# A change to a kernel

A Trainium2 kernel in raw Bass. Each change is traced through the code before it is run; then its result is given, and at the end why.

## The inputs

From the reference program:

~~~python
kernel_name = 'mk_cond_seq_d1_seqx_r2_a1fec1'
~~~

The reference program's inputs, by name, type and shape:

~~~text
x: float32 [32, 128, 512]
cond_1024: float32 [32, 512]
mask_BxSxSx11_ik0: int32 [32, 128, 128, 11]
L0_cond_W_self: float32 [512, 1024]
L0_cond_b_self: float32 [512]
L0_cond_w_bias: float32 [11]
L0_cond_b_bias: float32 []
L0_cond_Wq: float32 [2, 512, 512]
L0_cond_bq: float32 [2, 512]
L0_cond_Wk: float32 [2, 512, 512]
L0_cond_bk: float32 [2, 512]
L0_cond_Wout: float32 [2, 16, 32, 512]
L0_cond_bout: float32 [2, 512]
~~~

## The kernel

This version passes the check below.

~~~python
from contextlib import ExitStack
import numpy as np
import concourse.bass as bass
from concourse import mybir
F32 = mybir.dt.float32
F32R = mybir.dt.float32r
I32 = mybir.dt.int32
ALU = mybir.AluOpType
ACT = mybir.ActivationFunctionType
AX_X = mybir.AxisListType.X
P = 128
NEG = -9000000000000000.0
def cond_gat_kernel(nc, xkT, xrT, xT, condT, member, adj, WvT, WqqT, b_self, w_bias, b_bias, WqT, bq, WkT, bk,
                    WoT, bout, v_dram, out):
    B, _, FC, N = xT.shape
    F = FC * P
    G, _, _, GB, R = xrT.shape
    L = w_bias.shape[1]
    M = N - R
    MP, DH, D = 32, 32, 2
    HP = F // (2 * DH)
    NB = N // 32
    TOK, REST, KT = GB * N, GB * R, B * M
    KH = KT // 2
    BH = B // 2
    KB = KT // P
    SCALE = float(1.0 / np.sqrt(DH))
    assert HP == 2 * FC and KT % P == 0 and 4 * MP == P and KH <= 512
    with ExitStack() as ctx:
        def sb(name, shape, dt=F32, where=ctx):
            return where.enter_context(nc.sbuf_tensor(name, shape, dt))
        def sem(name):
            return ctx.enter_context(nc.semaphore(name))
        wv_hi, wv_lo = sb("wv_hi", [P, FC, F], F32R), sb("wv_lo", [P, FC, F], F32R)
        kT = sb("kT", [P, HP, KT])
        sf_kv = sb("sf_kv", [P, FC, KT])
        cvec = sb("cvec", [P, F], F32R)
        onehot = sb("onehot", [P, KT], F32R)
        ones = sb("ones", [P, P])
        ind = sb("ind", [P, B])
        cond_sb = sb("cond_sb", [P, FC, P])
        bself_c, bq_c, bk_c = sb("bself_c", [P, FC]), sb("bq_c", [P, HP]), sb("bk_c", [P, HP])
        wb_r, bb_r = sb("wb_r", [P, L]), sb("bb_r", [P, 1])
        x_raw = sb("x_raw", [P, 2, FC, 2 * R])
        x_hi, x_lo = sb("x_hi", [P, FC, REST], F32R), sb("x_lo", [P, FC, REST], F32R)
        x_pair = sb("x_pair", [P, 2 * KH])
        x_sum = sb("x_sum", [P, REST])
        adj_sb = sb("adj_sb", [P, NB * M, L], I32)
        count = sb("count", [P, NB * M])
        comb_c = [sb(f"comb_c{k}", [P, NB * M]) for k in range(2)]
        comb = [sb(f"comb{k}", [P, GB, NB * M]) for k in range(2)]
        t_red = [sb(f"t_red{k}", [P, HP * NB]) for k in range(3)]
        with ExitStack() as first:
            xk_hi, xk_lo = sb("xk_hi", [P, FC, KT], F32R, first), sb("xk_lo", [P, FC, KT], F32R, first)
            xk_raw = sb("xk_raw", [P, FC, KT], F32, first)
        wq_hi, wq_lo = sb("wq_hi", [P, FC, 2 * F], F32R), sb("wq_lo", [P, FC, 2 * F], F32R)
        with ExitStack() as first:
            wo_hi = [sb(f"wo_hi{d}", [P, FC, F], F32R, first) for d in range(D)]
            wo_lo = [sb(f"wo_lo{d}", [P, FC, F], F32R, first) for d in range(D)]
        sf_hi, sf_lo = sb("sf_hi", [P, FC, GB, N], F32R), sb("sf_lo", [P, FC, GB, N], F32R)
        sf = [sb(f"sf{k}", [P, FC, GB, N]) for k in range(2)]
        with ExitStack() as first:
            kv_hi, kv_lo = sb("kv_hi", [P, FC, KT], F32R, first), sb("kv_lo", [P, FC, KT], F32R, first)
        qT = sb("qT", [P, HP, TOK])
        x_res = sb("x_res", [P, 2, FC, N])
        with ExitStack() as first:
            wk_hi, wk_lo = sb("wk_hi", [P, FC, 2 * F], F32R, first), sb("wk_lo", [P, FC, 2 * F], F32R, first)
        k_bd = sb("k_bd", [P, HP, GB, P])
        v_bd = sb("v_bd", [P, GB, HP, 2 * DH])
        with ExitStack() as first:
            v_out = [sb(f"v_out{k}", [P, 2 * F], F32, first)[:, 0:F] for k in range(2)]
        wT = [sb(f"wT{k}", [P, HP, N]) for k in range(2)]
        SLOTS = 10
        with ExitStack() as first:
            stage = [sb(f"stage{k}", [P, F], F32, first) for k in range(SLOTS)]
        s = [sb(f"s{k}", [P, HP * NB, 32]) for k in range(3)]
        w = [sb(f"w{k}", [P, HP * NB, 32]) for k in range(2)]
        psum = ctx.enter_context(nc.psum_tensor("psum", [P, 8, 512], F32))
        bank = [psum[:, k, :] for k in range(8)]
        aff = [psum[:, 3:5, :], psum[:, 5:7, :]]
        out_ps = bank[7]
        stage_full = [sem(f"stage_full{k}") for k in range(SLOTS)]
        xk_full = [sem(f"xk_full{c}") for c in range(FC + 1)]
        cond_full, small_full, bout_full = sem("cond_full"), sem("small_full"), sem("bout_full")
        raw_full = [sem(f"raw_full{k}") for k in range(2)]
        adj_full, comb_full = sem("adj_full"), [sem(f"comb_full{k}") for k in range(2)]
        v_out_free = [sem(f"v_out_free{k}") for k in range(2)]
        v_full = sem("v_full")
        xres_full = [sem(f"xres_full{k}") for k in range(2)]
        stored = [sem(f"stored{k}") for k in range(2)]
        ones_ready, onehot_zeroed = sem("ones_ready"), sem("onehot_zeroed")
        k_zeroed, v_zeroed, w_zeroed, w_preset = sem("k_zeroed"), sem("v_zeroed"), sem("w_zeroed"), sem("w_preset")
        w_rounded, w_split = sem("w_rounded"), sem("w_split")
        xk_rounded, xk_split = sem("xk_rounded"), sem("xk_split")
        xk_paired, xk_summed, kv_sums_done, kv_onehot = sem("xk_paired"), sem("xk_summed"), sem("kv_sums_done"), sem("kv_onehot")
        cond_done, cond_rounded, cond_split = sem("cond_done"), sem("cond_rounded"), sem("cond_split")
        bk_scaled = sem("bk_scaled")
        kv_mm, kv_kept, kv_rounded, kv_split = sem("kv_mm"), sem("kv_kept"), sem("kv_rounded"), sem("kv_split")
        key_mm, key_kept = sem("key_mm"), sem("key_kept")
        val_mm, val_kept = sem("val_mm"), sem("val_kept")
        x_rounded, x_split, x_paired, x_summed = sem("x_rounded"), sem("x_split"), sem("x_paired"), sem("x_summed")
        sums_done, onehot_done = sem("sums_done"), sem("onehot_done")
        sf_mm, sf_kept, sf_rounded, sf_split, kv_filled = sem("sf_mm"), sem("sf_kept"), sem("sf_rounded"), sem("sf_split"), sem("kv_filled")
        q_mm, q_kept = sem("q_mm"), sem("q_kept")
        kbd_done = sem("kbd_done")
        adj_step, comb_done = sem("adj_step"), sem("comb_done")
        aff_done, s_done, s_added, s_maxed, s_shifted, s_exped = (sem("aff_done"), sem("s_done"), sem("s_added"),
                                                                  sem("s_maxed"), sem("s_shifted"), sem("s_exped"))
        s_summed, s_inverted, w_done, wt_done = sem("s_summed"), sem("s_inverted"), sem("w_done"), sem("wt_done")
        pv_done, sf_added, result_done = sem("pv_done"), sem("sf_added"), sem("result_done")
        SMALLS = 6
        NKV, NKEY, NVAL = 2 * FC, 2 * HP, D * KB
        WV, WQQ, WK, WO, WQ = 0, 4, 8, 16, 24
        LOADS = 32
        def split_index(load):
            return load if load < WQQ else load - FC
        def key_unit(i):
            pair, k = divmod(i, 4)
            return 2 * pair + k % 2, k // 2
        def early_bank(u):
            return u % 6
        def early_freed(u):
            if u < NKV:
                return kv_rounded, u + 1
            if u < NKV + NKEY:
                return key_kept, u - NKV + 1
            return val_kept, u - NKV - NKEY + 1
        MAIN = [("sum", 0, 0)]
        for g in range(G):
            MAIN += [("self", g, o) for o in range(FC)] + [("query", g, o) for o in range(HP - 1)]
            MAIN += [("sum", g + 1, 0)] * (g + 1 < G) + [("query", g, HP - 1)]
        def main_bank(u):
            return bank[MAIN.index(u) % 3]
        def main_freed(u):
            kind, g, o = u
            if kind == "sum":
                return onehot_done, g + 1
            if kind == "self":
                return sf_rounded, g * FC + o + 1
            return q_kept, g * HP + o + 1
        block = ctx.enter_context(nc.Block())
        @block.sync
        def _(sp):
            def load_weight(i):
                slot = i % SLOTS
                if i >= SLOTS:
                    old = i - SLOTS
                    if WQQ <= old < WK:
                        sp.wait_ge(cond_done, 1)
                    else:
                        sp.wait_ge(w_split, split_index(old) + 1)
                if i < WQQ:
                    src = WvT[i * P:(i + 1) * P, :]
                elif i < WK:
                    src = WqqT[(i - WQQ) * P:(i - WQQ + 1) * P, :]
                elif i < WO:
                    half, c = divmod(i - WK, FC)
                    src = WkT[c * P:(c + 1) * P, half * F:(half + 1) * F]
                elif i < WQ:
                    d, c = divmod(i - WO, FC)
                    src = WoT[d, c * P:(c + 1) * P, :]
                else:
                    half, c = divmod(i - WQ, FC)
                    src = WqT[c * P:(c + 1) * P, half * F:(half + 1) * F]
                sp.dma_start(stage[slot][:], src).then_inc(stage_full[slot], 16)
            def load_raw(g, h):
                if g > 0:
                    sp.wait_ge(x_split, (g - 1) * 2 + h + 1)
                    sp.wait_ge(x_paired, (g - 1) * 2 + h + 1)
                sp.dma_start(x_raw[:, h].rearrange("p c (b r) -> p c b r", b=2),
                             xrT[g, :, :, 2 * h:2 * h + 2, :]).then_inc(raw_full[h], 16)
            def load_adj(g, k):
                if g * 2 + k > 0:
                    sp.wait_ge(adj_step, (g * 2 + k - 1) * 5 + 3)
                sp.dma_start(adj_sb[:].rearrange("p a l -> p (a l)"), adj[g, k]).then_inc(adj_full, 16)
            def spread_comb(g, k):
                sp.wait_ge(comb_done, g * 2 + k + 1)
                if g > 1:
                    sp.wait_ge(s_added, (g - 1) * GB)
                for d in range(D):
                    for b2 in range(2):
                        for e in range(2):
                            dst, src = (2 * d + e) * MP, (2 * d + b2) * MP
                            sp.dma_start(comb[g % 2][dst:dst + MP, 2 * k + b2, :], comb_c[k][src:src + MP, :]
                                         ).then_inc(comb_full[g % 2], 16)
            def load_values(g):
                if g > 0:
                    sp.wait_ge(pv_done, g * GB)
                for d in range(D):
                    for e in range(2):
                        row = (2 * d + e) * MP
                        for b in range(GB):
                            at = (g * GB + b) * M
                            sp.dma_start(v_bd[row:row + M, b, :, e * DH:(e + 1) * DH],
                                         v_dram[at:at + M, d, :].rearrange("m (h f) -> m h f", h=HP)
                                         [:, :, e * DH:(e + 1) * DH]).then_inc(v_full, 16)
            def load_res(g, b):
                i = g * GB + b
                if i >= 2:
                    sp.wait_ge(stored[b % 2], i // 2 * 16)
                sp.dma_start(x_res[:, b % 2], xT[i]).then_inc(xres_full[b % 2], 16)
            def store(g, b):
                i = g * GB + b
                sp.wait_ge(result_done, i + 1)
                sp.dma_start(out[i], x_res[:, b % 2]).then_inc(stored[b % 2], 16)
            for c in range(FC):
                sp.dma_start(xk_raw[:, c, 0:KH], xkT[0, :, c, :]).then_inc(xk_full[c], 16)
                load_weight(WV + c)
            sp.dma_start(cond_sb[:], condT.rearrange("(c p) b -> p c b", p=P)).then_inc(cond_full, 16)
            for c in range(FC):
                load_weight(WQQ + c)
            sp.dma_start(xk_raw[:, :, KH:KT], xkT[1]).then_inc(xk_full[FC], 16)
            sp.dma_start(ind[:], member).then_inc(small_full, 16)
            sp.dma_start(bself_c[:], b_self).then_inc(small_full, 16)
            sp.dma_start(bq_c[:], bq).then_inc(small_full, 16)
            sp.dma_start(bk_c[:], bk).then_inc(small_full, 16)
            sp.dma_start(wb_r[:], w_bias.partition_broadcast(P)).then_inc(small_full, 16)
            sp.dma_start(bb_r[:], b_bias.partition_broadcast(P)).then_inc(small_full, 16)
            for i in range(WK, WO):
                load_weight(i)
            load_adj(0, 0)
            load_raw(0, 0)
            load_raw(0, 1)
            for i in range(WO, WO + FC):
                load_weight(i)
            load_adj(0, 1)
            spread_comb(0, 0)
            for i in range(WO + FC, LOADS):
                load_weight(i)
            spread_comb(0, 1)
            load_raw(1, 0)
            load_raw(1, 1)
            for i in range(NVAL):
                d, r = divmod(i, KB)
                sp.wait_ge(val_kept, i + 1)
                sp.dma_start(v_dram[r * P:(r + 1) * P, d, :], v_out[i % 2]).then_inc(v_out_free[i % 2], 16)
            load_res(0, 0)
            load_res(0, 1)
            sp.wait_ge(v_zeroed, 1)
            for d in range(D):
                for e in range(2):
                    row = (2 * d + e) * MP + M
                    sp.dma_start(v_bd[row:row + 1, :, :, e * DH:(e + 1) * DH].rearrange("o b h g -> o (b h) g"),
                                 bout[d, e:e + 1]).then_inc(bout_full, 16)
            for k in range(2):
                sp.wait_ge(v_out_free[k], 16 * (NVAL // 2))
            load_values(0)
            for g in range(G):
                if g > 0:
                    load_res(g, 0)
                    load_res(g, 1)
                if g + 1 < G:
                    load_adj(g + 1, 0)
                store(g, 0)
                load_res(g, 2)
                if g + 1 < G:
                    spread_comb(g + 1, 0)
                    load_adj(g + 1, 1)
                store(g, 1)
                load_res(g, 3)
                if g + 2 < G:
                    load_raw(g + 2, 0)
                    load_raw(g + 2, 1)
                if g + 1 < G:
                    spread_comb(g + 1, 1)
                    load_values(g + 1)
                store(g, 2)
                store(g, 3)
            for k in range(2):
                sp.wait_ge(stored[k], 16 * G * GB // 2)
        @block.tensor
        def _(pe):
            def three_pass(ps, a_hi, a_lo, b_hi, b_lo, ready=None, close=True):
                for c in range(FC):
                    if ready is not None:
                        ready(c)
                    nc.tensor.matmul(ps, a_hi(c), b_hi(c), start=(c == 0), stop=False)
                    nc.tensor.matmul(ps, a_hi(c), b_lo(c), start=False, stop=False)
                    mm = nc.tensor.matmul(ps, a_lo(c), b_hi(c), start=False, stop=(close and c == FC - 1))
                return mm
            def early(u):
                if u >= 6:
                    pe.wait_ge(*early_freed(u - 6))
                return bank[early_bank(u)]
            def kv_main(h, o, ready=None):
                cols, toks = slice(o * P, (o + 1) * P), slice(h * KH, (h + 1) * KH)
                three_pass(early(h * FC + o)[:, 0:KH], lambda c: wv_hi[:, c, cols], lambda c: wv_lo[:, c, cols],
                           lambda c: xk_hi[:, c, toks], lambda c: xk_lo[:, c, toks], ready, close=False)
            def kv_cond(h, o):
                if o == 0:
                    pe.wait_ge(cond_split, 1)
                    pe.wait_ge(kv_onehot, h + 1)
                nc.tensor.matmul(bank[early_bank(h * FC + o)][:, 0:KH], cvec[:, o * P:(o + 1) * P],
                                 onehot[:, h * KH:(h + 1) * KH], start=False, stop=True).then_inc(kv_mm, 1)
            def kv_sums(h):
                pe.wait_ge(xk_summed, h + 1)
                if h == 0:
                    pe.wait_ge(ones_ready, 1)
                else:
                    pe.wait_ge(kv_onehot, 1)
                nc.tensor.matmul(bank[6][:, 0:KH], ones[:], x_pair[:, 0:KH], start=True, stop=True
                                 ).then_inc(kv_sums_done, 1)
            def split_of(load):
                return lambda c: pe.wait_ge(w_split, split_index(load) + c + 1)
            def first_ready(c):
                pe.wait_ge(xk_split, c + 1)
                pe.wait_ge(w_split, split_index(WV) + c + 1)
            kv_main(0, 0, first_ready)
            kv_main(0, 1)
            kv_main(0, 2)
            kv_sums(0)
            pe.wait_ge(cond_full, 16)
            for c in range(FC):
                pe.wait_ge(stage_full[WQQ + c], 16)
                mm = nc.tensor.matmul(bank[7], cond_sb[:, c, :], stage[WQQ + c][:], start=(c == 0), stop=(c == FC - 1))
            mm.then_inc(cond_done, 1)
            kv_main(0, 3)
            for o in range(FC):
                kv_cond(0, o)
            pe.wait_ge(xk_split, FC + 1)
            kv_main(1, 0)
            kv_main(1, 1)
            kv_sums(1)
            kv_cond(1, 0)
            kv_cond(1, 1)
            kv_main(1, 2)
            kv_cond(1, 2)
            kv_main(1, 3)
            kv_cond(1, 3)
            for i in range(NKEY):
                hp, h = key_unit(i)
                cols, toks = slice(hp * P, (hp + 1) * P), slice(h * KH, (h + 1) * KH)
                if i in (0, 2):
                    pe.wait_ge(kv_split, (h + 1) * FC)
                three_pass(early(NKV + i)[:, 0:KH], lambda c: wk_hi[:, c, cols], lambda c: wk_lo[:, c, cols],
                           lambda c: kv_hi[:, c, toks], lambda c: kv_lo[:, c, toks],
                           split_of(WK + hp // FC * FC) if h == 0 and hp % FC == 0 else None).then_inc(key_mm, 1)
            for i in range(NVAL):
                d, r = divmod(i, KB)
                toks = slice(r * P, (r + 1) * P)
                three_pass(early(NKV + NKEY + i), lambda c: kv_hi[:, c, toks], lambda c: kv_lo[:, c, toks],
                           lambda c: wo_hi[d][:, c, :], lambda c: wo_lo[d][:, c, :],
                           split_of(WO + d * FC) if r == 0 else None).then_inc(val_mm, 1)
            def fresh(u):
                i = MAIN.index(u)
                if i >= 3:
                    pe.wait_ge(*main_freed(MAIN[i - 3]))
                else:
                    last = max(v for v in range(NKV + NKEY + NVAL) if early_bank(v) == i)
                    pe.wait_ge(*early_freed(last))
                return main_bank(u)
            def sums(g):
                ps = fresh(("sum", g, 0))
                pe.wait_ge(x_summed, (g + 1) * 2)
                nc.tensor.matmul(ps[:, 0:REST], ones[:], x_sum[:], start=True, stop=True).then_inc(sums_done, 1)
            def self_features(g, o):
                ps = fresh(("self", g, o))[:, 0:REST]
                cols = slice(o * P, (o + 1) * P)
                if o == 0:
                    pe.wait_ge(x_split, (g + 1) * 2)
                three_pass(ps, lambda c: wv_hi[:, c, cols], lambda c: wv_lo[:, c, cols],
                           lambda c: x_hi[:, c, :], lambda c: x_lo[:, c, :], close=False)
                if o == 0:
                    pe.wait_ge(onehot_done, g + 1)
                nc.tensor.matmul(ps, cvec[:, cols], onehot[:, 0:REST], start=False, stop=True).then_inc(sf_mm, 1)
            def queries(g, o):
                ps = fresh(("query", g, o))
                cols = slice(o * P, (o + 1) * P)
                if o == 0:
                    pe.wait_ge(sf_split, (g + 1) * FC)
                three_pass(ps, lambda c: wq_hi[:, c, cols], lambda c: wq_lo[:, c, cols],
                           lambda c: sf_hi[:, c].rearrange("p b n -> p (b n)"),
                           lambda c: sf_lo[:, c].rearrange("p b n -> p (b n)"),
                           split_of(WQ + o // FC * FC) if g == 0 and o % FC == 0 else None).then_inc(q_mm, 1)
            def scores(g, b):
                i = g * GB + b
                if b == 0:
                    pe.wait_ge(kbd_done, (g + 1) * 4)
                    pe.wait_ge(q_kept, (g + 1) * HP)
                if i >= 2:
                    pe.wait_ge(s_done, i - 1)
                else:
                    pe.wait_ge(val_kept, NVAL)
                for hp in range(HP):
                    mm = nc.tensor.matmul(aff[b % 2][:, hp // 4, hp % 4 * N:(hp % 4 + 1) * N], k_bd[:, hp, b, :],
                                          qT[:, hp, b * N:(b + 1) * N], start=True, stop=True)
                mm.then_inc(aff_done, 1)
            def attend(g, b):
                i = g * GB + b
                pe.wait_ge(wt_done, i + 1)
                if b == 0:
                    pe.wait_ge(v_full, (g + 1) * 16 * 4 * GB)
                    if g == 0:
                        pe.wait_ge(bout_full, 64)
                if i > 0:
                    pe.wait_ge(sf_added, i)
                for hp in range(HP):
                    rows = slice(hp % 2 * 2 * DH, (hp % 2 + 1) * 2 * DH)
                    mm = nc.tensor.matmul(out_ps[rows, hp // 2 * N:(hp // 2 + 1) * N], v_bd[:, b, hp, :],
                                          wT[i % 2][:, hp, :], start=True, stop=True)
                mm.then_inc(pv_done, 1)
            sums(0)
            for o in range(FC):
                self_features(0, o)
            for o in range(HP - 1):
                queries(0, o)
            sums(1)
            queries(0, HP - 1)
            for g in range(G):
                n = g + 1
                if n == G:
                    for b in range(GB):
                        scores(g, b)
                    for b in range(GB):
                        attend(g, b)
                    break
                for b in range(GB):
                    self_features(n, b)
                    scores(g, b)
                queries(n, 0)
                attend(g, 0)
                queries(n, 1)
                queries(n, 2)
                attend(g, 1)
                queries(n, 3)
                queries(n, 4)
                attend(g, 2)
                queries(n, 5)
                queries(n, 6)
                attend(g, 3)
                if n + 1 < G:
                    sums(n + 1)
                queries(n, 7)
        @block.scalar
        def _(act):
            def round_weight(i):
                act.wait_ge(stage_full[i % SLOTS], (i // SLOTS + 1) * 16)
                nc.scalar.activation(weight_hi(i), stage[i % SLOTS][:], ACT.Copy).then_inc(w_rounded, 1)
            def weight_hi(i):
                if i < WQQ:
                    return wv_hi[:, i, :]
                if i < WO:
                    half, c = divmod(i - WK, FC)
                    return wk_hi[:, c, half * F:(half + 1) * F]
                if i < WQ:
                    return wo_hi[(i - WO) // FC][:, (i - WO) % FC, :]
                half, c = divmod(i - WQ, FC)
                return wq_hi[:, c, half * F:(half + 1) * F]
            def kv_out(u):
                h, o = divmod(u, FC)
                toks = slice(h * KH, (h + 1) * KH)
                act.wait_ge(kv_mm, u + 1)
                ps = bank[early_bank(u)][:, 0:KH]
                nc.scalar.activation(sf_kv[:, o, toks], ps, ACT.Identity, bias=bself_c[:, o:o + 1]).then_inc(kv_kept, 1)
                nc.scalar.activation(kv_hi[:, o, toks], ps, ACT.Identity, bias=bself_c[:, o:o + 1]).then_inc(kv_rounded, 1)
            def key_out(i):
                hp, h = key_unit(i)
                act.wait_ge(key_mm, i + 1)
                nc.scalar.activation(kT[:, hp, h * KH:(h + 1) * KH], bank[early_bank(NKV + i)][:, 0:KH], ACT.Identity,
                                     bias=bk_c[:, hp:hp + 1], scale=SCALE).then_inc(key_kept, 1)
            def value_out(i):
                act.wait_ge(val_mm, i + 1)
                if i >= 2:
                    act.wait_ge(v_out_free[i % 2], i // 2 * 16)
                nc.scalar.activation(v_out[i % 2], bank[early_bank(NKV + NKEY + i)], ACT.Copy).then_inc(val_kept, 1)
            def round_x(g, h):
                act.wait_ge(raw_full[h], (g + 1) * 16)
                if g > 0:
                    act.wait_ge(sf_mm, g * FC)
                nc.scalar.activation(x_hi[:, :, h * 2 * R:(h + 1) * 2 * R], x_raw[:, h], ACT.Copy).then_inc(x_rounded, 1)
            def fill_kv(g):
                src = sf_kv[:, :, g * GB * M:(g + 1) * GB * M].rearrange("p c (b m) -> p c b m", b=GB)
                if g == 0:
                    act.wait_ge(val_mm, NVAL)
                else:
                    act.wait_ge(q_mm, g * HP)
                if g > 1:
                    act.wait_ge(result_done, (g - 1) * GB)
                nc.scalar.activation(sf[g % 2][:, :, :, 0:M], src, ACT.Copy).then_inc(kv_filled, 1)
                nc.scalar.activation(sf_hi[:, :, :, 0:M], src, ACT.Copy).then_inc(kv_filled, 1)
            def self_out(g, o):
                act.wait_ge(sf_mm, g * FC + o + 1)
                ps = main_bank(("self", g, o))[:, 0:REST].rearrange("p (b r) -> p b r", b=GB)
                nc.scalar.activation(sf[g % 2][:, o, :, M:N], ps, ACT.Identity, bias=bself_c[:, o:o + 1]).then_inc(sf_kept, 1)
                nc.scalar.activation(sf_hi[:, o, :, M:N], ps, ACT.Identity, bias=bself_c[:, o:o + 1]).then_inc(sf_rounded, 1)
            def query_out(g, o):
                act.wait_ge(q_mm, g * HP + o + 1)
                if o == 0 and g > 0:
                    act.wait_ge(aff_done, g * GB)
                nc.scalar.activation(qT[:, o, :], main_bank(("query", g, o)), ACT.Identity, bias=bq_c[:, o:o + 1]
                                     ).then_inc(q_kept, 1)
            def place_keys(g):
                if g == 0:
                    act.wait_ge(k_zeroed, 1)
                else:
                    act.wait_ge(aff_done, g * GB)
                for j in range(4):
                    rows = slice(j * MP, (j + 1) * MP)
                    nc.scalar.activation(k_bd[rows, :, :, j * MP:j * MP + M],
                                         kT[rows, :, g * GB * M:(g + 1) * GB * M].rearrange("p h (b m) -> p h b m", b=GB),
                                         ACT.Copy).then_inc(kbd_done, 1)
            def exponent(g, b):
                i = g * GB + b
                act.wait_ge(s_shifted, i + 1)
                nc.scalar.activation(s[i % 3][:, :, 0:M], s[i % 3][:, :, 0:M], ACT.Exp).then_inc(s_exped, 1)
            for c in range(FC):
                act.wait_ge(xk_full[c], 16)
                nc.scalar.activation(xk_hi[:, c, 0:KH], xk_raw[:, c, 0:KH], ACT.Copy).then_inc(xk_rounded, 1)
                round_weight(WV + c)
            act.wait_ge(xk_full[FC], 16)
            nc.scalar.activation(xk_hi[:, :, KH:KT], xk_raw[:, :, KH:KT], ACT.Copy).then_inc(xk_rounded, 1)
            round_weight(WK)
            round_weight(WK + 1)
            act.wait_ge(cond_done, 1)
            nc.scalar.activation(cvec[:], bank[7], ACT.Copy).then_inc(cond_rounded, 1)
            round_weight(WK + 2)
            round_weight(WK + 3)
            act.wait_ge(small_full, 16 * SMALLS)
            for u in range(FC):
                kv_out(u)
            round_weight(WK + 4)
            for u in range(FC, NKV):
                kv_out(u)
                if u < NKV - 1:
                    round_weight(WK + 5 + u - FC)
            act.wait_ge(bk_scaled, 1)
            for i in range(NKEY):
                key_out(i)
                if i % 2 == 0:
                    round_weight(WO + i // 2)
            round_x(0, 0)
            round_x(0, 1)
            for i in range(NVAL):
                value_out(i)
                if i < 8:
                    round_weight(WQ + i)
            place_keys(0)
            fill_kv(0)
            for o in range(FC):
                self_out(0, o)
            query_out(0, 0)
            query_out(0, 1)
            round_x(1, 0)
            query_out(0, 2)
            query_out(0, 3)
            round_x(1, 1)
            for o in range(4, HP):
                query_out(0, o)
            for g in range(G):
                n = g + 1
                if n == G:
                    for b in range(GB):
                        exponent(g, b)
                    break
                fill_kv(n)
                self_out(n, 0)
                self_out(n, 1)
                exponent(g, 0)
                self_out(n, 2)
                exponent(g, 1)
                self_out(n, 3)
                exponent(g, 2)
                place_keys(n)
                query_out(n, 0)
                query_out(n, 1)
                exponent(g, 3)
                query_out(n, 2)
                query_out(n, 3)
                if n + 1 < G:
                    round_x(n + 1, 0)
                query_out(n, 4)
                query_out(n, 5)
                if n + 1 < G:
                    round_x(n + 1, 1)
                query_out(n, 6)
                query_out(n, 7)
        @block.vector
        def _(dve):
            def split_weight(i):
                j = split_index(i)
                dve.wait_ge(w_rounded, j + 1)
                if i < WQQ:
                    lo, hi = wv_lo[:, i, :], wv_hi[:, i, :]
                elif i < WO:
                    half, c = divmod(i - WK, FC)
                    lo, hi = wk_lo[:, c, half * F:(half + 1) * F], wk_hi[:, c, half * F:(half + 1) * F]
                elif i < WQ:
                    lo, hi = wo_lo[(i - WO) // FC][:, (i - WO) % FC, :], wo_hi[(i - WO) // FC][:, (i - WO) % FC, :]
                else:
                    half, c = divmod(i - WQ, FC)
                    lo, hi = wq_lo[:, c, half * F:(half + 1) * F], wq_hi[:, c, half * F:(half + 1) * F]
                nc.vector.tensor_tensor(lo, stage[i % SLOTS][:], hi.bitcast(F32), ALU.subtract).then_inc(w_split, 1)
            def kv_mark(h):
                dve.wait_ge(kv_sums_done, h + 1)
                if h == 0:
                    dve.wait_ge(small_full, 16 * SMALLS)
                nc.vector.scalar_tensor_tensor(
                    out=onehot[:, h * KH:(h + 1) * KH].rearrange("p (b m) -> p b m", m=M),
                    in0=bank[6][:, 0:KH].rearrange("p (b m) -> p b m", m=M), scalar=0.0,
                    in1=ind[:, h * BH:(h + 1) * BH].unsqueeze(2).broadcast_to([P, BH, M]),
                    op0=ALU.not_equal, op1=ALU.mult).then_inc(kv_onehot, 1)
            def kv_low(u):
                h, o = divmod(u, FC)
                toks = slice(h * KH, (h + 1) * KH)
                dve.wait_ge(kv_rounded, u + 1)
                dve.wait_ge(kv_kept, u + 1)
                nc.vector.tensor_tensor(kv_lo[:, o, toks], sf_kv[:, o, toks], kv_hi[:, o, toks].bitcast(F32),
                                        ALU.subtract).then_inc(kv_split, 1)
            def combine(g, k):
                i = g * 2 + k
                if i >= 2:
                    dve.wait_ge(comb_full[(g - 1) % 2], ((g - 1) // 2 * 16 + (k + 1) * 8) * 16)
                dve.wait_ge(adj_full, (i + 1) * 16)
                nc.vector.tensor_reduce(count[:], adj_sb[:], AX_X, ALU.add).then_inc(adj_step, 1)
                dve.wait_ge(adj_step, i * 5 + 1)
                nc.vector.tensor_tensor(adj_sb[:].bitcast(F32), adj_sb[:],
                                        wb_r[:].unsqueeze(1).broadcast_to([P, NB * M, L]), ALU.mult).then_inc(adj_step, 1)
                dve.wait_ge(adj_step, i * 5 + 2)
                nc.vector.tensor_reduce(comb_c[k][:], adj_sb[:].bitcast(F32), AX_X, ALU.add).then_inc(adj_step, 1)
                nc.vector.tensor_scalar(count[:], count[:], 0.0, NEG, ALU.is_le, ALU.mult).then_inc(adj_step, 1)
                dve.wait_ge(adj_step, i * 5 + 4)
                nc.vector.scalar_tensor_tensor(out=comb_c[k][:], in0=comb_c[k][:], scalar=bb_r[:, 0:1], in1=count[:],
                                               op0=ALU.add, op1=ALU.add).then_inc(comb_done, 1)
                dve.wait_ge(comb_done, i + 1)
                dve.nop().then_inc(adj_step, 1)
            def mark(g):
                dve.wait_ge(sums_done, g + 1)
                if g > 0:
                    dve.wait_ge(sf_mm, g * FC)
                else:
                    dve.wait_ge(kv_mm, NKV)
                nc.vector.scalar_tensor_tensor(
                    out=onehot[:, 0:REST].rearrange("p (b r) -> p b r", b=GB),
                    in0=main_bank(("sum", g, 0))[:, 0:REST].rearrange("p (b r) -> p b r", b=GB), scalar=0.0,
                    in1=ind[:, g * GB:(g + 1) * GB].unsqueeze(2).broadcast_to([P, GB, R]),
                    op0=ALU.not_equal, op1=ALU.mult).then_inc(onehot_done, 1)
            def self_low(g, o):
                dve.wait_ge(sf_rounded, g * FC + o + 1)
                dve.wait_ge(kv_filled, (g + 1) * 2)
                nc.vector.tensor_tensor(sf_lo[:, o], sf[g % 2][:, o], sf_hi[:, o].bitcast(F32), ALU.subtract
                                        ).then_inc(sf_split, 1)
            def turn_scores(g, b):
                i = g * GB + b
                dve.wait_ge(aff_done, i + 1)
                if i >= 3:
                    dve.wait_ge(w_done, i - 2)
                else:
                    dve.wait_ge(w_split, LOADS - FC)
                nc.vector.transpose(s[i % 3][:].rearrange("p a m -> p (a m)"), aff[b % 2].rearrange("p a n -> p (a n)")
                                    ).then_inc(s_done, 1)
            def top(g, b):
                i = g * GB + b
                dve.wait_ge(s_added, i + 1)
                nc.vector.tensor_reduce(t_red[i % 3][:], s[i % 3][:, :, 0:M], AX_X, ALU.max).then_inc(s_maxed, 1)
            def total(g, b):
                i = g * GB + b
                dve.wait_ge(s_exped, i + 1)
                nc.vector.tensor_reduce(t_red[i % 3][:], s[i % 3][:, :, 0:M], AX_X, ALU.add).then_inc(s_summed, 1)
                dve.wait_ge(s_summed, i + 1)
                nc.vector.reciprocal(t_red[i % 3][:], t_red[i % 3][:]).then_inc(s_inverted, 1)
            def turn_weights(g, b):
                i = g * GB + b
                dve.wait_ge(w_done, i + 1)
                if i >= 2:
                    dve.wait_ge(pv_done, i - 1)
                else:
                    dve.wait_ge(v_out_free[i], 16 * (NVAL // 2))
                nc.vector.transpose(wT[i % 2][:].rearrange("p h n -> p (h n)"), w[i % 2][:].rearrange("p a m -> p (a m)")
                                    ).then_inc(wt_done, 1)
            def result(g, b):
                i = g * GB + b
                dve.wait_ge(pv_done, i + 1)
                own = sf[g % 2][:, :, b, :]
                nc.vector.tensor_tensor(own, out_ps.rearrange("p (c n) -> p c n", c=FC), own, ALU.add).then_inc(sf_added, 1)
                dve.wait_ge(sf_added, i + 1)
                dve.wait_ge(xres_full[b % 2], (i // 2 + 1) * 16)
                slot = x_res[:, b % 2]
                nc.vector.scalar_tensor_tensor(out=slot, in0=own, scalar=0.0, in1=slot, op0=ALU.max, op1=ALU.add
                                               ).then_inc(result_done, 1)
            for c in range(FC):
                split_weight(WV + c)
            dve.wait_ge(small_full, 16 * SMALLS)
            nc.vector.tensor_scalar(bk_c[:], bk_c[:], SCALE, None, ALU.mult).then_inc(bk_scaled, 1)
            kv_mark(0)
            dve.wait_ge(cond_rounded, 1)
            nc.vector.tensor_tensor(cvec[B:2 * B, :], bank[7][B:2 * B, :], cvec[B:2 * B, :].bitcast(F32), ALU.subtract
                                    ).then_inc(cond_split, 1)
            for c in range(FC):
                split_weight(WK + c)
            for u in range(FC):
                kv_low(u)
            kv_mark(1)
            split_weight(WK + 4)
            for u in range(FC, NKV):
                kv_low(u)
                if u < NKV - 1:
                    split_weight(WK + 5 + u - FC)
            for i in range(FC):
                split_weight(WO + i)
            combine(0, 0)
            for i in range(FC, 2 * FC):
                split_weight(WO + i)
            combine(0, 1)
            for i in range(8):
                split_weight(WQ + i)
            mark(0)
            for o in range(FC):
                self_low(0, o)
            mark(1)
            for g in range(G):
                n = g + 1
                if n == G:
                    turn_scores(g, 0)
                    turn_scores(g, 1)
                    top(g, 0)
                    top(g, 1)
                    total(g, 0)
                    turn_scores(g, 2)
                    total(g, 1)
                    top(g, 2)
                    turn_weights(g, 0)
                    turn_scores(g, 3)
                    turn_weights(g, 1)
                    total(g, 2)
                    top(g, 3)
                    result(g, 0)
                    turn_weights(g, 2)
                    result(g, 1)
                    total(g, 3)
                    result(g, 2)
                    turn_weights(g, 3)
                    result(g, 3)
                    break
                self_low(n, 0)
                turn_scores(g, 0)
                top(g, 0)
                self_low(n, 1)
                turn_scores(g, 1)
                total(g, 0)
                top(g, 1)
                self_low(n, 2)
                turn_scores(g, 2)
                turn_weights(g, 0)
                total(g, 1)
                top(g, 2)
                self_low(n, 3)
                turn_scores(g, 3)
                turn_weights(g, 1)
                total(g, 2)
                top(g, 3)
                result(g, 0)
                turn_weights(g, 2)
                combine(n, 0)
                total(g, 3)
                result(g, 1)
                turn_weights(g, 3)
                result(g, 2)
                combine(n, 1)
                result(g, 3)
                if n + 1 < G:
                    mark(n + 1)
        @block.gpsimd
        def _(pool):
            def x_low(g, h):
                cols = slice(h * 2 * R, (h + 1) * 2 * R)
                pool.wait_ge(x_rounded, g * 2 + h + 1)
                nc.gpsimd.tensor_tensor(x_lo[:, :, cols], x_raw[:, h], x_hi[:, :, cols].bitcast(F32), ALU.subtract
                                        ).then_inc(x_split, 1)
                pair = x_pair[:, 0:4 * R].rearrange("p (c t) -> p c t", c=2)
                i = g * 2 + h
                if i > 0:
                    pool.wait_ge(x_summed, i)
                else:
                    pool.wait_ge(kv_sums_done, 2)
                nc.gpsimd.tensor_tensor(pair, x_raw[:, h, 0:2], x_raw[:, h, 2:4], ALU.add).then_inc(x_paired, 1)
                pool.wait_ge(x_paired, i + 1)
                if g > 0:
                    pool.wait_ge(sums_done, g)
                nc.gpsimd.tensor_tensor(x_sum[:, cols], pair[:, 0], pair[:, 1], ALU.add).then_inc(x_summed, 1)
            def add_comb(g, b):
                i = g * GB + b
                pool.wait_ge(s_done, i + 1)
                if b == 0:
                    pool.wait_ge(comb_full[g % 2], (g // 2 + 1) * 16 * 16)
                view = s[i % 3][:, :, 0:M].rearrange("p (h q) m -> p h q m", h=HP)
                nc.gpsimd.tensor_tensor(
                    view, view,
                    comb[g % 2][:, b, :].rearrange("p (q m) -> p q m", q=NB).unsqueeze(1).broadcast_to([P, HP, NB, M]),
                    ALU.add).then_inc(s_added, 1)
            def shift(g, b):
                i = g * GB + b
                pool.wait_ge(s_maxed, i + 1)
                nc.gpsimd.tensor_tensor(s[i % 3][:, :, 0:M], s[i % 3][:, :, 0:M],
                                        t_red[i % 3][:].unsqueeze(2).broadcast_to([P, HP * NB, M]),
                                        ALU.subtract).then_inc(s_shifted, 1)
            def normalise(g, b):
                i = g * GB + b
                pool.wait_ge(s_inverted, i + 1)
                if i >= 2:
                    pool.wait_ge(wt_done, i - 1)
                nc.gpsimd.tensor_tensor(w[i % 2][:, :, 0:M], s[i % 3][:, :, 0:M],
                                        t_red[i % 3][:].unsqueeze(2).broadcast_to([P, HP * NB, M]),
                                        ALU.mult).then_inc(w_done, 1)
            nc.gpsimd.memset(ones[:], 1.0).then_inc(ones_ready, 1)
            for c in range(FC):
                pool.wait_ge(xk_rounded, c + 1)
                nc.gpsimd.tensor_tensor(xk_lo[:, c, 0:KH], xk_raw[:, c, 0:KH], xk_hi[:, c, 0:KH].bitcast(F32),
                                        ALU.subtract).then_inc(xk_split, 1)
            pair = x_pair[:].rearrange("p (c t) -> p c t", c=2)
            for h in range(2):
                cols = slice(h * KH, (h + 1) * KH)
                if h == 1:
                    pool.wait_ge(xk_rounded, FC + 1)
                    nc.gpsimd.tensor_tensor(xk_lo[:, :, cols], xk_raw[:, :, cols], xk_hi[:, :, cols].bitcast(F32),
                                            ALU.subtract).then_inc(xk_split, 1)
                    pool.wait_ge(kv_sums_done, 1)
                nc.gpsimd.tensor_tensor(pair, xk_raw[:, 0:2, cols], xk_raw[:, 2:4, cols], ALU.add).then_inc(xk_paired, 1)
                pool.wait_ge(xk_paired, h + 1)
                nc.gpsimd.tensor_tensor(pair[:, 0], pair[:, 0], pair[:, 1], ALU.add).then_inc(xk_summed, 1)
            x_low(0, 0)
            x_low(0, 1)
            pool.wait_ge(key_mm, NKEY)
            nc.gpsimd.memset(k_bd[:], 0.0).then_inc(k_zeroed, 1)
            nc.gpsimd.memset(v_bd[:], 0.0).then_inc(v_zeroed, 1)
            pool.wait_ge(w_split, LOADS - FC)
            for k in range(2):
                nc.gpsimd.memset(w[k][:], 0.0).then_inc(w_zeroed, 1)
            pool.wait_ge(w_zeroed, 2)
            for k in range(2):
                nc.gpsimd.memset(w[k][:, :, M:M + 1], 1.0).then_inc(w_preset, 1)
            pool.wait_ge(w_preset, 2)
            x_low(1, 0)
            x_low(1, 1)
            for g in range(G):
                n = g + 1
                add_comb(g, 0)
                shift(g, 0)
                add_comb(g, 1)
                normalise(g, 0)
                shift(g, 1)
                add_comb(g, 2)
                normalise(g, 1)
                shift(g, 2)
                add_comb(g, 3)
                normalise(g, 2)
                shift(g, 3)
                normalise(g, 3)
                if n + 1 < G:
                    x_low(n + 1, 0)
                    x_low(n + 1, 1)
_GROUPS = 8
def kernel(**inputs):
    import numpy as _np
    import concourse.bacc as _bacc
    from concourse import mybir as _mybir
    from concourse.bass_utils import run_bass_kernel_spmd as _run
    x = _np.asarray(inputs["x"])
    cond = _np.asarray(inputs["cond_1024"])
    adj = _np.asarray(inputs["mask_BxSxSx11_ik0"])
    W_self = _np.asarray(inputs["L0_cond_W_self"])
    b_self = _np.asarray(inputs["L0_cond_b_self"])
    w_bias = _np.asarray(inputs["L0_cond_w_bias"])
    b_bias = _np.asarray(inputs["L0_cond_b_bias"])
    Wq, bq = _np.asarray(inputs["L0_cond_Wq"]), _np.asarray(inputs["L0_cond_bq"])
    Wk, bk = _np.asarray(inputs["L0_cond_Wk"]), _np.asarray(inputs["L0_cond_bk"])
    Wout, bout = _np.asarray(inputs["L0_cond_Wout"]), _np.asarray(inputs["L0_cond_bout"])
    B, N, F = x.shape
    G, GB, M = _GROUPS, B // _GROUPS, 20
    D, L = Wq.shape[0], adj.shape[-1]
    FC, HP = F // 128, F // 64
    xT = x.reshape(B, N, FC, 128).transpose(0, 3, 2, 1)
    xk = x[:, :M].reshape(2, B // 2 * M, FC, 128).transpose(0, 3, 2, 1)
    xr = x[:, M:].reshape(G, GB, N - M, FC, 128).transpose(0, 4, 3, 1, 2)
    both = _np.stack([adj[:, :, :M, :], adj[:, :M, :, :].transpose(0, 2, 1, 3)], axis=1)
    both = both.reshape(G, 2, 2, D, N // 32, 32, M, L).transpose(0, 1, 3, 2, 5, 4, 6, 7)
    both = both.reshape(G, 2, 128, N // 32 * M * L)
    def by_pair(a):
        return a.reshape(D, HP, 2, 32).transpose(0, 2, 3, 1).reshape(128, HP)
    def pair_columns(a):
        return a.reshape(D, HP, 2, 32, F).transpose(4, 1, 0, 2, 3).reshape(F, D * F)
    member = _np.zeros((128, B), _np.float32)
    for _i in range(B):
        member[_i, _i] = member[B + _i, _i] = 1.0
    cond4 = _np.zeros((F, 128), _np.float32)
    cond4[:, :B] = cond.T
    cond4[:, B:2 * B] = cond.T
    bout2 = bout.reshape(D, 1, HP, 2, 32).transpose(0, 3, 1, 2, 4)
    bout2 = _np.broadcast_to(bout2, (D, 2, GB, HP, 32)).reshape(D, 2, GB * HP, 32)
    named = {
        "xkT": xk, "xrT": xr, "xT": xT, "condT": cond4, "member": member, "adj": both,
        "WvT": W_self[:, :F].T, "WqqT": W_self[:, F:].T,
        "b_self": b_self.reshape(FC, 128).T, "w_bias": w_bias.reshape(1, L), "b_bias": b_bias.reshape(1, 1),
        "WqT": pair_columns(Wq), "bq": by_pair(bq), "WkT": pair_columns(Wk), "bk": by_pair(bk),
        "WoT": Wout.reshape(D, F, F).transpose(0, 2, 1),
        "bout": bout2,
    }
    nc = _bacc.Bacc("TRN2", target_bir_lowering=False, num_devices=1, dynamic_dma_scratch_size=1024)
    arrays, args = {}, []
    for name, a in named.items():
        a = _np.ascontiguousarray(a)
        arrays[f"in_{name}_dram"] = a
        args.append(nc.dram_tensor(f"in_{name}_dram", a.shape, _mybir.dt.from_np(a.dtype), kind="ExternalInput").ap())
    args.append(nc.dram_tensor("v_dram", (B * M, D, F), _mybir.dt.float32, kind="Internal").ap())
    args.append(nc.dram_tensor("out_dram", xT.shape, _mybir.dt.float32, kind="ExternalOutput").ap())
    cond_gat_kernel(nc, *args)
    r = _run(nc, [arrays], core_ids=[0])
    return _np.ascontiguousarray(r.results[0]["out_dram"].transpose(0, 3, 2, 1)).reshape(B, N, F)
~~~

## The check

Each version is built for the chip and then run in the instruction-level simulator with its race detector on. The run must end, and the outputs must be finite and agree with the reference within bounds. A version can fail by a data race, a semaphore race, a deadlock, NaN or inf, wrong values, a read of memory that it has not written, or a refusal by the build. The simulator fills memory that was never written with NaN and refuses most reads of bytes that still belong to an earlier tile.

## Change 1, to the kernel above

~~~diff
--- before.py
+++ after.py
@@ -36,7 +36,7 @@
         sf_kv = sb("sf_kv", [P, FC, KT])
         cvec = sb("cvec", [P, F], F32R)
         onehot = sb("onehot", [P, KT], F32R)
-        ones = sb("ones", [P, P])
+        ones = sb("ones", [P, P], F32R)
         ind = sb("ind", [P, B])
         cond_sb = sb("cond_sb", [P, FC, P])
         bself_c, bq_c, bk_c = sb("bself_c", [P, FC]), sb("bq_c", [P, HP]), sb("bk_c", [P, HP])
@@ -44,7 +44,6 @@
         x_raw = sb("x_raw", [P, 2, FC, 2 * R])
         x_hi, x_lo = sb("x_hi", [P, FC, REST], F32R), sb("x_lo", [P, FC, REST], F32R)
         x_pair = sb("x_pair", [P, 2 * KH])
-        x_sum = sb("x_sum", [P, REST])
         adj_sb = sb("adj_sb", [P, NB * M, L], I32)
         count = sb("count", [P, NB * M])
         comb_c = [sb(f"comb_c{k}", [P, NB * M]) for k in range(2)]
@@ -98,7 +97,7 @@
         kv_mm, kv_kept, kv_rounded, kv_split = sem("kv_mm"), sem("kv_kept"), sem("kv_rounded"), sem("kv_split")
         key_mm, key_kept = sem("key_mm"), sem("key_kept")
         val_mm, val_kept = sem("val_mm"), sem("val_kept")
-        x_rounded, x_split, x_paired, x_summed = sem("x_rounded"), sem("x_split"), sem("x_paired"), sem("x_summed")
+        x_rounded, x_split = sem("x_rounded"), sem("x_split")
         sums_done, onehot_done = sem("sums_done"), sem("onehot_done")
         sf_mm, sf_kept, sf_rounded, sf_split, kv_filled = sem("sf_mm"), sem("sf_kept"), sem("sf_rounded"), sem("sf_split"), sem("kv_filled")
         q_mm, q_kept = sem("q_mm"), sem("q_kept")
@@ -127,8 +126,8 @@
             return val_kept, u - NKV - NKEY + 1
         MAIN = [("sum", 0, 0)]
         for g in range(G):
-            MAIN += [("self", g, o) for o in range(FC)] + [("query", g, o) for o in range(HP - 1)]
-            MAIN += [("sum", g + 1, 0)] * (g + 1 < G) + [("query", g, HP - 1)]
+            MAIN += [("self", g, o) for o in range(FC)] + [("query", g, o) for o in range(HP)]
+            MAIN += [("sum", g + 1, 0)] * (g + 1 < G)
         def main_bank(u):
             return bank[MAIN.index(u) % 3]
         def main_freed(u):
@@ -166,7 +165,6 @@
             def load_raw(g, h):
                 if g > 0:
                     sp.wait_ge(x_split, (g - 1) * 2 + h + 1)
-                    sp.wait_ge(x_paired, (g - 1) * 2 + h + 1)
                 sp.dma_start(x_raw[:, h].rearrange("p c (b r) -> p c b r", b=2),
                              xrT[g, :, :, 2 * h:2 * h + 2, :]).then_inc(raw_full[h], 16)
             def load_adj(g, k):
@@ -298,7 +296,7 @@
                     pe.wait_ge(ones_ready, 1)
                 else:
                     pe.wait_ge(kv_onehot, 1)
-                nc.tensor.matmul(bank[6][:, 0:KH], ones[:], x_pair[:, 0:KH], start=True, stop=True
+                nc.tensor.matmul(bank[6][:, 0:KH], ones[:].bitcast(F32), x_pair[:, 0:KH], start=True, stop=True
                                  ).then_inc(kv_sums_done, 1)
             def split_of(load):
                 return lambda c: pe.wait_ge(w_split, split_index(load) + c + 1)
@@ -351,8 +349,11 @@
                 return main_bank(u)
             def sums(g):
                 ps = fresh(("sum", g, 0))
-                pe.wait_ge(x_summed, (g + 1) * 2)
-                nc.tensor.matmul(ps[:, 0:REST], ones[:], x_sum[:], start=True, stop=True).then_inc(sums_done, 1)
+                pe.wait_ge(x_split, (g + 1) * 2)
+                for c in range(FC):
+                    nc.tensor.matmul(ps[:, 0:REST], ones[:], x_hi[:, c, :], start=(c == 0), stop=False)
+                    mm = nc.tensor.matmul(ps[:, 0:REST], ones[:], x_lo[:, c, :], start=False, stop=(c == FC - 1))
+                mm.then_inc(sums_done, 1)
             def self_features(g, o):
                 ps = fresh(("self", g, o))[:, 0:REST]
                 cols = slice(o * P, (o + 1) * P)
@@ -402,10 +403,9 @@
             sums(0)
             for o in range(FC):
                 self_features(0, o)
-            for o in range(HP - 1):
+            for o in range(HP):
                 queries(0, o)
             sums(1)
-            queries(0, HP - 1)
             for g in range(G):
                 n = g + 1
                 if n == G:
@@ -428,9 +428,9 @@
                 queries(n, 5)
                 queries(n, 6)
                 attend(g, 3)
+                queries(n, 7)
                 if n + 1 < G:
                     sums(n + 1)
-                queries(n, 7)
         @block.scalar
         def _(act):
             def round_weight(i):
@@ -766,17 +766,6 @@
                 pool.wait_ge(x_rounded, g * 2 + h + 1)
                 nc.gpsimd.tensor_tensor(x_lo[:, :, cols], x_raw[:, h], x_hi[:, :, cols].bitcast(F32), ALU.subtract
                                         ).then_inc(x_split, 1)
-                pair = x_pair[:, 0:4 * R].rearrange("p (c t) -> p c t", c=2)
-                i = g * 2 + h
-                if i > 0:
-                    pool.wait_ge(x_summed, i)
-                else:
-                    pool.wait_ge(kv_sums_done, 2)
-                nc.gpsimd.tensor_tensor(pair, x_raw[:, h, 0:2], x_raw[:, h, 2:4], ALU.add).then_inc(x_paired, 1)
-                pool.wait_ge(x_paired, i + 1)
-                if g > 0:
-                    pool.wait_ge(sums_done, g)
-                nc.gpsimd.tensor_tensor(x_sum[:, cols], pair[:, 0], pair[:, 1], ALU.add).then_inc(x_summed, 1)
             def add_comb(g, b):
                 i = g * GB + b
                 pool.wait_ge(s_done, i + 1)
~~~

### Trace

1. The diff, in order.
- `ones` changes from F32 to F32R, still [P, P].
- `x_sum` [P, REST] is removed.
- The semaphores `x_paired` and `x_summed` are removed.
- `MAIN` puts `("sum", g+1, 0)` after `("query", g, HP-1)`, which alters the PSUM banks 0 to 2 and the pairs used by `fresh`.
- `load_raw` loses its `x_paired` wait on `x_raw`.
- `kv_sums` reads `ones[:].bitcast(F32)`.
- `sums(g)` waits on `x_split` and issues 8 matmuls over `x_hi` and `x_lo`.
- In the prologue, `queries(0, 7)` comes before `sums(1)`. In the steady loop, `queries(n, 7)` comes before `sums(n + 1)`.
- `x_low` loses the pair and sum work, with its waits on `kv_sums_done`, `x_summed`, `x_paired` and `sums_done`.

2. Sizes. The host gives M = 20 and `_GROUPS = 8`. One query bank holds 512 columns, and `aff` gives HP·N = 1024. With F = 512, FC = 4 and HP = 8, this gives N = 128 and R = 108. `B // 2 * M` with GB = 4 and B = 32 gives KH = 320 and REST = 432. SBUF use falls by 432·4 = 1728 bytes. That is a multiple of 32, so later buffers shift together and their mutual overlaps keep their shape.

3. Does any use of a removed name remain? `x_sum` was written only in `x_low` and read only in `sums`; both places are replaced. `x_summed` was waited on in `sums` and `x_low`, and both waits are gone. `x_paired` was waited on in `load_raw` and `x_low`, both gone. `xk_paired` and `xk_summed` are separate and stay defined. No name is left undefined.

4. Who writes `ones`? `nc.gpsimd.memset(ones[:], 1.0).then_inc(ones_ready, 1)` now writes an F32R view. The value 1.0 is unchanged by rounding, and the four bytes are the F32 value too. `kv_sums(0)` waits `ones_ready` 1 and reads the bytes as F32 beside the F32 `x_pair`, so both operands share a dtype. `sums` reads `ones` as F32R beside the F32R `x_hi` and `x_lo`, again matching. PE reached `sums(0)` after `kv_sums(0)`, so `ones_ready` was already observed. Is the memset itself legal with an F32R output? All other memsets in the kernel write F32 tiles. The Trainium skill does not say whether a memset may carry this dtype. The writer does produce the F32R type under that name, as the ACT copies do for the weights. This stays a residual doubt, with no line showing a refusal.

5. Bank rotation, first trips. `MAIN` now reads: sum0 = 0, self0 = 1..4, query0 = 5..12, sum1 = 13, self1 = 14..17, query1 = 18..25, sum2 = 26. `fresh(sum1)` uses bank 13 % 3 = 1 and waits for MAIN[10] = query(0,5), that is `q_kept` 6. Query(0,5) was in bank 1, so this is the right reader. `queries(0,7)` is index 12, bank 0, and waits for MAIN[9] = query(0,4), `q_kept` 5. self(1,0) waits for query(0,6), self(1,1) for query(0,7), self(1,2) for sum1 through `onehot_done` 2. Emission order on PE is query7, sum1, self1, which agrees with the list.

6. Middle and last trips. sum2 = 26 is bank 2 and waits for MAIN[23] = query(1,5), `q_kept` 14. For the iteration with n = 7, `n + 1 < G` is false, so `sums` is skipped, and the list has no sum after g = 7. The order matches there too. ACT and DVE find their banks by `main_bank(u)`, so they follow the same list.

7. Are the new reads of `x_hi` and `x_lo` filled? `pe.wait_ge(x_split, (g + 1) * 2)` needs both halves. `x_low` waits `x_rounded` `g*2+h+1` before subtracting, so ACT's `x_hi` is ordered through Pool. For g = 0 the value is 2, for g = 1 it is 4, for g = 7 it is 16, equal to the number of `x_low` calls, 16. All 432 columns are covered by two halves of 216.

8. Can the next group overwrite `x_hi` while `sums` still reads it? `round_x(g, h)` waits `sf_mm` `g*FC`. For g = 1 that is 4, incremented by the last self matmul of group 0. `sums(0)` is earlier on PE, and the Trainium skill's TensorE page states that matmuls complete in program order. The 8 sum matmuls have therefore ended. `x_lo` is rewritten only after `x_rounded` of that same group, which inherits the order. For g = 2, `sf_mm` 8 comes after `sums(1)` equally. No race.

9. `x_raw` reuse. The remaining Pool reader is the subtraction, and `load_raw` waits `x_split` `(g-1)*2+h+1`. ACT's read ended before Pool passed `x_rounded`. With the `x_paired` waits gone, could a later `x_split` increment meet an earlier wait? The second `x_low` is behind the first on one Pool queue, which the PSUM page gives as strict FIFO. The completion join is over all eight cores, and each core finishes its share of the first before its share of the second. The counts therefore rise in order. The two halves also write disjoint columns.

10. `x_pair` after the removal. Its only remaining uses are the kv sums. The old `kv_sums_done` 2 wait guarded the overwrite by `x_low`, and that write is gone. The later Pool memset of `k_bd` waits `key_mm` NKEY itself, so no reused buffer leaned on the removed wait.

11. Accumulation. `start=(c == 0)` is only on the first hi matmul and `stop` only on the last lo. The group covers columns 0:432 of one bank with no other group interleaved. `mark` waits `sums_done` `g+1`, incremented once by the last matmul, so it reads a finished sum.

12. Values. The test is `not_equal` 0.0. A token of zeros gives hi = lo = 0 and an exact zero. Another token gives the sum of hi + lo, close to the feature sum and zero only by a rare exact cancellation. The mark is 0 or `ind`, so the small rounding has no further effect.

13. Deadlock, prologue. `sums(1)` needs `q_kept` 6 and `x_split` 4. ACT reaches `round_x(1,1)` after `query_out(0,3)`, with `sf_mm` 4 already met, while PE has produced the queries. Queries need `sf_split` 4, which DVE issues before `mark(1)`. DVE stops at `mark(1)` until `sums_done` 2. PE needs nothing later from DVE to get there, since the WQ splits precede `mark(0)`. It closes.

14. Deadlock, steady loop. `mark(n + 1)` follows `result(g, 3)`. PE issues `attend(g,3)`, then `queries(n,7)`, then `sums(n+1)`. `queries(n,7)` waits for query(n,4), which ACT keeps after `round_x(n+1,0)`. That needs the raw load, issued after `store(g,1)`, hence `pv_done` for b = 1, which PE gave before query(n,3). `spread_comb(n,0)` before it needs `combine(n,0)`; DVE reaches that after `result(g,0)` and `turn_weights(g,2)`. `turn_weights(g,2)` needs Pool's `normalise(g,2)`, whose inputs come from earlier scores. `x_low(n+1,·)` comes after `normalise(g,3)`, fed by `exponent(g,3)` and `total(g,3)`, none of which waits on `sums(n+1)`. No cycle.

15. `onehot` is overwritten by `mark(n+1)` only after `sf_mm` `(n+1)*FC`, and self(n+1,0) waits `onehot_done` before reading it. Moving the sum does not alter this.

16. Weighing. The riskiest new access is the read of `x_hi`/`x_lo` by `sums`, closed by the `x_split` wait before it and by the `sf_mm` wait in `round_x` after it. The bank rotation stays consistent with issue order. What remains is the F32R memset, for which no line shows a fault. The forecast is a pass, with a build refusal as the main alternative.

Verdict before the run: it passes the check (chance of passing: 66 in 100).

### Result

The version was refused by the build.

~~~text
AssertionError: memset: ap has dtype dt.float32r, which MEMSET cannot write (the compiler back end fails NEFF generation with NCC_IXCG864, an ISA check); memset a float32 bitcast of the access pattern instead, ap.bitcast(dt.float32), which fills it with the constant's float32 bits (a float32r matmul truncates the low 12 mantissa bits of whatever the tile holds)
  line 894, in kernel: cond_gat_kernel(nc, *args)
  line 762, in cond_gat_kernel: @block.gpsimd
  line 793, in _: nc.gpsimd.memset(ones[:], 1.0).then_inc(ones_ready, 1)
~~~

## Trying a fix

Step 4 raised this doubt about the F32R output and left it open; line 793, `nc.gpsimd.memset(ones[:], 1.0)`, answers it with dt.float32r refused for MEMSET. The new `ones` dtype set it off. The memset needs a float32 view, as the message advises; the other memsets printed here already write F32 tiles.

~~~diff
--- before.py
+++ after.py
@@ -791,5 +791,5 @@
                                         t_red[i % 3][:].unsqueeze(2).broadcast_to([P, HP * NB, M]),
                                         ALU.mult).then_inc(w_done, 1)
-            nc.gpsimd.memset(ones[:], 1.0).then_inc(ones_ready, 1)
+            nc.gpsimd.memset(ones[:].bitcast(F32), 1.0).then_inc(ones_ready, 1)
             for c in range(FC):
                 pool.wait_ge(xk_rounded, c + 1)
~~~

The memset now writes F32 through a view of the same bytes, and 1.0 has only zero mantissa bits, so the F32R matmuls in `sums` read exactly 1.0. Sizes, counts and `ones_ready` stay as they are. The refusal came during construction, so a later fault could still show, above all in the F32R sums or the moved bank rotation. The waits on `x_split` and `sf_mm` order those reads, so a pass is likely. Chance of passing: 88 in 100.

The patched version passed the check.

The run confirms that the float32 view clears the refusal and that the rest of the change passes with it; the patched version was not run on a chip. The patch cures the fault for the check. It gives up no overlap and no part of the change: `ones` stays F32R and `sums` keeps its eight matmuls. No other printed memset writes an F32R tile.

## Why change 1 failed

The rule that decides the case comes from the build's message: MEMSET has no float32r output, so such a tile is filled through a float32 view. Before the change `ones` was an F32 tile, so its memset never met the rule. The value also survives the truncation that the message describes, since the mantissa of 1.0 is all zeros, and `kv_sums` reads the same bytes as F32.

On a chip. The build refuses this version, so no program exists and nothing reaches a chip.

The trace in hindsight. Step 4 went wrong. It reached the right question, "Is the memset itself legal with an F32R output?", noted that all other memsets write F32 tiles, and then closed on "no line showing a refusal". Its sentence "The writer does produce the F32R type under that name" is false, since the build refuses that memset. It leaned on the ACT copies of the weights, but an ACTIVATE that writes F32R says nothing about MEMSET. The printed code gave a hint, not a proof: before the change every F32R tile is written by an ACT copy or activation or by a tensor operation (`xk_lo`, `cvec`, `onehot`), and never by a memset.

Step 16 named the `x_hi`/`x_lo` read as the riskiest access and kept the memset as the remaining doubt, with a build refusal as the main alternative to a pass.

The patched version keeps the new bank rotation, the dropped waits and the moved `sums`. Its pass agrees in the simulator with the deciding steps 5, 6, 8, 9, 13 and 14. Step 12's rare exact cancellation was not shown by any run.

To carry over. When a tile's dtype is changed to float32r for a matmul, check each instruction that writes the tile under the new dtype, since a MEMSET cannot write float32r although ACT and tensor operations in the same kernel do.
